# A change to a kernel

A Trainium2 kernel in raw Bass for eight cores. Each change is traced through the code before it is run; then its result is given, and at the end why.

## The inputs

From the reference program:

~~~python
kernel_name = 'mk_macaron_d2_jaxref_1024_60a23d'
~~~

The reference program's inputs, by name, type and shape, before any split over the cores:

~~~text
L0_attn_resid: float32 [8, 2048, 1024]
L0_attn_norm_w: float32 [1024]
L0_attn_skip_w: float32 [2048, 1024]
L0_attn_in_w: float32 [2048, 1024]
L0_attn_conv_w: float32 [2048, 4]
L0_attn_conv_b: float32 [2048]
L0_attn_wd1: float32 [64, 2048]
L0_attn_wd2: float32 [2048, 64]
L0_attn_wd2_b: float32 [2048]
L0_attn_wb: float32 [16, 2048]
L0_attn_wc: float32 [16, 2048]
L0_attn_A_log: float32 [2048, 16]
L0_attn_W_D: float32 [2048]
L0_attn_out_w: float32 [1024, 2048]
L0_ffn_w_freq_real: float32 [1024, 1024]
L0_ffn_w_freq_imag: float32 [1024, 1024]
L0_ffn_bias: float32 [1024]
L1_attn_w_qkv: float32 [1024, 3072]
L1_attn_b_qkv: float32 [3072]
L1_attn_w_proj: float32 [1024, 1024]
L1_attn_b_proj: float32 [1024]
L1_attn_bias_table: float32 [225, 16]
L1_ffn_W_r: float32 [1024, 1024]
L1_ffn_W_k: float32 [1024, 1024]
L1_ffn_W_v: float32 [1024, 1024]
L1_ffn_mu_r: float32 [1024]
L1_ffn_mu_k: float32 [1024]
~~~

## The kernel

This version passes the check below. Parts that the changes do not touch are left out, as marked.

~~~python
import collections
import contextlib
import numpy as np
import ml_dtypes
import concourse.bass as bass
import concourse.mybir as mybir
from concourse.bass_utils import run_bass_kernel_spmd
F32 = mybir.dt.float32
BF16 = mybir.dt.bfloat16
AF = mybir.ActivationFunctionType
ALU = mybir.AluOpType
AX = mybir.AxisListType
NPBF = ml_dtypes.bfloat16
D = 1024
T = 2048
E = 2048
NC = 8
EPS = 1e-5
CW = (416, 416, 416, 416, 384)
C0 = (0, 416, 832, 1248, 1664)
TBW = (104, 104, 104, 104, 96)
LO5 = (8, 0, 0, 0, 0)
W5 = (408, 416, 416, 416, 392)
W6 = (408, 416, 416, 416, 393)
NCH = 5
WMAX = 416
NSLOT = 7
Phase = collections.namedtuple("Phase", "kind c units o lo w sub")
def attn_blocks(c):
    return [(b * 104, min(104, W5[c] - b * 104)) for b in range(4)]
def list_phases():
    out = []
    count = collections.Counter()
    def add(kind, c, units, lo, width, sub=""):
        out.append(Phase(kind, c, units, count[kind], lo, width, sub))
        count[kind] += 1
    def front(c):
        n = CW[c]
        add("LD", c, 8, 0, n)
        add("NM", c, 8, 0, n, "plainF")
        add("FF", c, 16, 0, n, "F")
        add("NM", c, 9, 0, n, "rms")
        add("IN", c, 38, 0, n)
        add("BC", c, 3, 0, n)
        add("DL", c, 20, 0, n)
# ... lines 46 to 71 left out
PHASES, STAGES = list_phases()
S_TAIL = 10
S_TOK = 256 + S_TAIL
def unit_times(ph, u):
    k = ph.kind
    if k == "NM":
        return (1.0, 0.1) if u < 4 else (1.2, 1.2)
    if k == "RK":
        return (2.0, 0.0 if u < 16 else 1.55)
    return {"LD": (1.1, 0.0), "FF": (2.0, 0.35), "IN": (2.0, 2.2), "BC": (1.0, 0.0),
            "DL": (1.75, 1.15), "OU": (2.0, 0.3), "QK": (1.85, 0.0), "VV": (2.6, 0.0),
            "AT": (1.9, 1.0), "PJ": (2.0, 0.65)}[k]
def make_plan():
    plan = []
    for st, (i0, i1) in enumerate(STAGES):
        c = st - 1
        times = [unit_times(p, u) for p in PHASES[i0:i1] for u in range(p.units)]
        if not 0 <= c < NCH:
            plan += [(c, 0)] * len(times)
            continue
# ... lines 92 to 98 left out
        for x in want:
            run += x
            upto = min(S_TOK, int(round(run)))
            plan.append((c, upto - done))
            done = upto
        assert done == S_TOK
    return plan
PLAN = make_plan()
def build_program():
    nc = bass.Bass("TRN2", target_bir_lowering=False)
    def din(name, shape, dt=F32):
        return nc.dram_tensor(name, shape, dt, kind="ExternalInput").ap()
    def scratch(name, shape, dt):
        return nc.dram_tensor(name, shape, dt, kind="Internal").ap()
    x_in = din("x_in", [D, T])
    out_t = nc.dram_tensor("out", [D, T], F32, kind="ExternalOutput").ap()
    CC = din("CC", [D, D], BF16)
    SS = din("SS", [D, D], BF16)
# ... lines 117 to 119 left out
    W_ALL = din("W_ALL", [52, 128, 2048])
# ... lines 121 to 131 left out
    Q_OH = din("Q_OH", [225, 64], BF16)
    EW24 = din("EW24", [24, 104], BF16)
    BK16 = din("BK16", [16, 16, 104], BF16)
    IDN = din("IDN", [128, 128], BF16)
# ... lines 136 to 138 left out
    U_IN, U_OUT, U_RKV, U_QKV, U_PJ = 0, 16, 24, 36, 48
# ... lines 140 to 149 left out
    with contextlib.ExitStack() as st_:
        EE = st_.enter_context
        def sb(name, shape, dt=F32):
            return EE(nc.sbuf_tensor(name, shape, dt))
        def sem(name):
            return EE(nc.semaphore(name))
        AR_N = 26816
        arena = sb("arena", [128, AR_N])
        a_off = [0]
        def carve(words):
            a0 = a_off[0]
            a_off[0] += words
            assert a_off[0] <= AR_N, a_off
            return arena[:, a0:a0 + words]
# ... lines 164 to 174 left out
        f_Cb, f_Sb, f_Wr, f_Wi, f_P, f_Q = (
            arena[:, 4096 * k:4096 * k + 4096].bitcast(BF16) for k in range(6))
        xF = sb("xF", [128, 8, WMAX])
        xG = sb("xG", [128, 8, 420])
        bAB = sb("bAB", [128, 16, WMAX], BF16)
        bA, bB = bAB[:, 0:8, :], bAB[:, 8:16, :]
# ... lines 181 to 185 left out
        rb = xnb
        stg = sb("stg", [128, 4, 420])
        s1, s2, s3 = sb("s1", [128, 420]), sb("s2", [128, 420]), sb("s3", [128, 420])
        yraw = sb("yraw", [128, 2, WMAX], BF16)
        ones_k = sb("ones_k", [128, 128], BF16)
# ... lines 191 to 227 left out
        smx = sb("smx", [128, 2, 4])
        cast_buf = [dflat[:, 0:4096].bitcast(BF16).rearrange("p (u m) -> p u m", m=2048),
                    xG.rearrange("p c t -> p (c t)")[:, 0:3072].bitcast(BF16)
                    .rearrange("p (u m) -> p u m", m=2048),
                    bAB.rearrange("p c t -> p (c t)")[:, 0:6144]
                    .rearrange("p (u m) -> p u m", m=2048)]
        cin = [dtb[:, k, :] for k in (0, 1)]
        acc = [dtb[:, k, :] for k in (2, 3)]
        tcv = [dtb[:, k, :] for k in (4, 5)]
        tsk = [dtb[:, k, :] for k in (6, 7)]
        sgs = [dtb[:, 8, 208 * k:208 * k + 208].bitcast(BF16) for k in (0, 1)]
        est = [dtb[:, k, :] for k in (0, 1)]
        dls = [dtb[:, k, :] for k in (2, 3, 4, 5)]
        dxs = [dtb[:, 6, 208 * k:208 * k + 208].bitcast(BF16) for k in (0, 1)]
        dxt = [dtb[:, 7 + 2 * k, 0:256].bitcast(BF16) for k in (0, 1)]
        xls = [dtb[:, k, :] for k in (0, 1, 2, 3)]
        pex = [dtb[:, k, 0:416].rearrange("p (h t) -> p h t", h=4) for k in (0, 1)]
        pbf = [dtb[:, 2, 208 * k:208 * k + 208].bitcast(BF16).rearrange("p (h t) -> p h t", h=4)
               for k in (0, 1)]
        ptb = [dtb[:, 3, 208 * k:208 * k + 208].bitcast(BF16).rearrange("p (h t) -> p h t", h=4)
               for k in (0, 1)]
        bk = [EE(nc.psum_tensor(f"bk{i}", [128, 512], F32)) for i in range(3)]
        bs = [EE(nc.psum_tensor(f"bs{i}", [128, 512], F32)) for i in range(4)]
        by = EE(nc.psum_tensor("by", [128, 512], F32))
        i_c, i_g, i_v, i_a, i_p, i_q = (sem(n) for n in ("i_c", "i_g", "i_v", "i_a", "i_p", "i_q"))
        f_c, f_l, f_m, f_e, f_n, f_o, f_s = (
            sem(n) for n in ("f_c", "f_l", "f_m", "f_e", "f_n", "f_o", "f_s"))
        cl = [sem(f"cl{k}") for k in range(3)]
        cs = [sem(f"cs{k}") for k in range(3)]
        wl = [sem(f"wl{k}") for k in range(NSLOT)]
        x_up = sem("x_up")
        xf_l, xg_l, xf_s = sem("xf_l"), sem("xg_l"), sem("xf_s")
        o_s = sem("o_s")
        st_c = sem("st_c")
        st_p = sem("st_p")
        ln_s, ln_v, ln_l, ln_r, ln_d, ln_n = (
            sem(n) for n in ("ln_s", "ln_v", "ln_l", "ln_r", "ln_d", "ln_n"))
        rm_q, rm_l, rm_r, rm_x, rm_p = (sem(n) for n in ("rm_q", "rm_l", "rm_r", "rm_x", "rm_p"))
        mx_0, mx_d, mx_k, mx_z = sem("mx_0"), sem("mx_d"), sem("mx_k"), sem("mx_z")
        ff_p = sem("ff_p")
        ip_p, ip_s, sg_v, cv_v, cv_t, x1_v, d1_p = (
            sem(n) for n in ("ip_p", "ip_s", "sg_v", "cv_v", "cv_t", "x1_v", "d1_p"))
        ip_c, ip_h = sem("ip_c"), sem("ip_h")
        st_sg = [sem("st_sg0"), sem("st_sg1")]
        st_x1 = sem("st_x1")
        bc_e, bc_p, bc_b, bc_d, st_cc = (sem(n) for n in ("bc_e", "bc_p", "bc_b", "bc_d", "st_cc"))
        dl_p, dl_e, dl_l, dl_x, dl_t, dl_o = (
            sem(n) for n in ("dl_p", "dl_e", "dl_l", "dl_x", "dl_t", "dl_o"))
        st_dl = [sem(f"st_dl{k}") for k in range(4)]
        st_dx = [sem(f"st_dx{k}") for k in range(2)]
        ou_p = sem("ou_p")
        rk_p, rk_t, rk_k, rk_s, rk_v = (sem(n) for n in ("rk_p", "rk_t", "rk_k", "rk_s", "rk_v"))
        qk_p, qk_e, vv_p, vv_e = (sem(n) for n in ("qk_p", "qk_e", "vv_p", "vv_e"))
        at_s, at_m, at_e, at_u, at_r, at_w, at_t, at_c, at_o, at_y = (
            sem(n) for n in ("at_s", "at_m", "at_e", "at_u", "at_r", "at_w", "at_t", "at_c",
                             "at_o", "at_y"))
        pj_p = sem("pj_p")
        cy_v = sem("cy_v")
        s_l = [sem("s_l0"), sem("s_l1")]
        s_cr = sem("s_cr")
        s_b, s_e, s_h, s_hc, s_z, s_y, s_yr, s_g = (
            sem(n) for n in ("s_b", "s_e", "s_h", "s_hc", "s_z", "s_y", "s_yr", "s_g"))
        free_before = {}
        bank_of = {}
        freed = [None, None, None]
        def use_bank(key, b, by_sem, value):
            free_before[key] = freed[b]
            bank_of[key] = b
            freed[b] = (by_sem, value)
        units_of = []
        ring_at = {}
        def use_unit(key, src, by_sem, value, at):
            ring_at[key] = len(units_of)
            units_of.append((src, by_sem, value, at))
        up_base = {}
        n_up = n_nm = at_unit = 0
        for ph in PHASES:
            k, o = ph.kind, ph.o
            if k in ("FF", "OU", "PJ", "RK"):
                up_base[k, o] = n_up
                n_up += 8
            if k in ("LD", "FF", "OU", "PJ"):
                use_bank(("mean", n_nm), 2, ln_n, 8 * (n_nm + 1))
            if k == "NM":
                use_bank(("sq", o), 0, ln_n, 8 * (o + 1))
                n_nm += 1
            for m in range(16 if k in ("FF", "OU") else 0):
                if m < 8:
                    use_bank((k, o, m), (1, 0)[m % 2], x_up, up_base[k, o] + m + 1)
                    if k == "FF":
                        use_unit((k, o, m), ("M", m), ff_p, 8 * o + m + 1, at_unit + 2 * m + 1)
                    else:
                        use_unit((k, o, m), ("W", U_OUT + m), ou_p, 8 * o + m + 1,
                                 at_unit + 2 * m + 1)
            if k == "IN":
                use_bank(("d1", o), 2, bc_e, o + 1)
                for m in range(16):
                    use_bank((k, o, m, 0), 1, ip_c, 16 * o + m + 1)
                    use_bank((k, o, m, 1), 0, sg_v, 16 * o + m + 1)
                    use_unit((k, o, m), ("W", U_IN + m), ip_p, 32 * o + 2 * m + 2,
                             at_unit + 2 * m + 1)
            if k == "BC":
                use_bank((k, o), 1, bc_b, o + 1)
            if k == "DL":
                for m in range(16):
                    use_bank((k, o, m), (0, 1)[m % 2], dl_e, 16 * o + m + 1)
                    use_bank((k, o, m, "t"), 2, dl_o, 16 * o + m + 1)
            if k == "RK":
                for m in range(24):
                    if m == 16 and ph.sub == "a":
                        use_bank(("mean", n_nm), 2, ln_n, 8 * (n_nm + 1))
                    if m < 8:
                        use_bank((k, o, m), (1, 0, 2)[m % 3], rk_t, 8 * o + m + 1)
                    elif m < 16:
                        use_bank((k, o, m), (1, 0, 2)[m % 3], rk_k, 8 * o + m - 8 + 1)
                    else:
# ... lines 344 to 370 left out
        def wait_bank(e, key):
            if free_before[key] is not None:
                e.wait_ge(free_before[key][0], free_before[key][1])
            return bk[bank_of[key]]
        def wait_unit(e, key):
            u = ring_at[key]
            e.wait_ge(wl[u % NSLOT], 16 * (u // NSLOT + 1))
            return ring[u % NSLOT]
        def pe_mean(e, nm, m, width, go=None):
            if m == 0:
                wait_bank(e, ("mean", nm))
            e.wait_ge(st_c, 8 * nm + m + 1)
            e.matmul(out=bk[2][:, 0:width], lhsT=ones_k[:, :], rhs=bA[:, m, 0:width],
                     start=m == 0, stop=m == 7)
        def pe_load(e, ph, nm):
            for m in range(8):
                if m >= 3:
                    pe_mean(e, nm, m - 3, ph.w)
                yield
# ... lines 390 to 403 left out
        def pe_ffn(e, ph, nm):
            o, n = ph.o, ph.w
            for m in range(8):
                b = wait_bank(e, (ph.kind, o, m))
                wv = wait_unit(e, (ph.kind, o, m)).rearrange("p (h c m) -> p h c m", h=2, c=8)
                for hl in range(2):
                    for kc in range(8):
                        if m == 0 and hl == 0:
                            e.wait_ge(ln_n, 8 * (nm - 1) + kc + 1)
                        h = e.matmul(out=b[:, 0:n], lhsT=wv[:, hl, kc, :], rhs=bC[:, kc, 0:n],
                                     start=hl == 0 and kc == 0, stop=hl == 1 and kc == 7)
# ... lines 415 to 420 left out
        def pe_in(e, ph, nm):
            o, n = ph.o, ph.w
            for m in range(19):
                if m < 16:
                    wv = wait_unit(e, ("IN", o, m)).rearrange("p (h c m) -> p h c m", h=2, c=8)
                for hl in range(2):
                    if m < 16:
                        b = wait_bank(e, ("IN", o, m, 1 - hl))
                        for kc in range(8):
                            if m == 0 and hl == 0:
                                e.wait_ge(ln_n, 8 * (nm - 1) + kc + 1)
                            h = e.matmul(out=b[:, 0:n], lhsT=wv[:, 1 - hl, kc, :],
                                         rhs=bC[:, kc, 0:n], start=kc == 0, stop=kc == 7)
# ... lines 434 to 445 left out
        def pe_bc(e, ph):
            o, tb = ph.o, TBW[ph.c]
            yield
            e.wait_ge(bc_e, o + 1)
            b = wait_bank(e, ("BC", o)).bitcast(BF16)
            for k in range(4):
                h = e.transpose(out=b[0:tb, 96 * k:96 * k + 96], in_=dbc[:, tb * k:tb * k + tb],
                                identity=idn[0:96, 0:96])
            h.then_inc(bc_p, 1)
            yield
            yield
# ... lines 457 to 489 left out
        def pe_mix(e, ph, nm):
            o, n = ph.o, ph.w
            for m in range(24):
# ... lines 493 to 504 left out
                h.then_inc(rk_p, 1)
                if m >= 19 and ph.sub == "a":
                    pe_mean(e, nm, m - 19, W5[ph.c])
                yield
        def pe_qk(e, ph, nm):
            o, n = ph.o, ph.w
            for m in range(16):
                b = wait_bank(e, ("QK", o, m))
                wv = wait_unit(e, ("QK", o, m // 2)).rearrange("p (h c m) -> p h c m", h=2, c=8)
                for kc in range(8):
                    if m == 0:
                        e.wait_ge(ln_n, 8 * (nm - 1) + kc + 1)
                    h = e.matmul(out=b[:, 0:n], lhsT=wv[:, m % 2, kc, :], rhs=bC[:, kc, 0:n],
                                 start=kc == 0, stop=kc == 7)
                h.then_inc(qk_p, 1)
                yield
# ... lines 521 to 581 left out
        def pe_proj(e, ph, nm):
            o, n = ph.o, ph.w
            for m in range(8):
                b = wait_bank(e, ("PJ", o, m))
                wv = wait_unit(e, ("PJ", o, m // 2)).rearrange("p (h c m) -> p h c m", h=2, c=8)
                for kc in range(8):
                    h = e.matmul(out=b[:, 0:n], lhsT=wv[:, m % 2, kc, :], rhs=bC[:, kc, 0:n],
                                 start=kc == 0, stop=kc == 7)
                h.then_inc(pj_p, 1)
                if m >= 3:
                    pe_mean(e, nm, m - 3, W6[ph.c])
                yield
        def pe_layers(e):
            nm = 0
            for ph in PHASES:
                k = ph.kind
                if k == "LD":
                    yield from pe_load(e, ph, nm)
                if k == "NM":
                    yield from pe_norm(e, ph)
                    nm += 1
# ... lines 603 to 622 left out
        def pe_scan(e, c):
            n, tb = CW[c], TBW[c]
            for t in range(S_TOK):
# ... lines 626 to 649 left out
                                     start=(j + q) % 16 == 0, stop=(j + q) % 16 == 15)
                    h.then_inc(s_y, 1)
                yield
        def act_stat(e, x, nm, m, lo, width, sem_in, value):
            e.wait_ge(sem_in, value)
            e.copy(out=bA[:, m, 0:width], in_=x[:, m, lo:lo + width])
            e.activation(out=bB[:, m, 0:width], in_=x[:, m, lo:lo + width],
                         func=AF.Square).then_inc(st_c, 1)
        def wait_front_done(e, fronts):
            if fronts:
                e.wait_ge(dl_x, 16 * fronts)
                e.wait_ge(st_x1, 256 * fronts)
        def wait_front_stored(e, fronts):
            if fronts:
                for k in range(4):
                    e.wait_ge(st_dl[k], 64 * fronts)
                for k in range(2):
                    e.wait_ge(st_dx[k], 128 * fronts)
                    e.wait_ge(st_sg[k], 128 * fronts)
        def act_load(e, ph, nm, fronts):
            wait_front_done(e, fronts)
            for m in range(8):
                act_stat(e, xF, nm, m, 0, ph.w, xf_l, 16 * (ph.c + 1))
                yield
        def act_norm(e, ph, last_up):
            o, n = ph.o, ph.w
            if last_up is not None:
                act_stat(e, xF if ph.sub == "rms" else xG, o, 7, ph.lo, n, x_up, last_up)
            yield
            yield
            e.wait_ge(st_p, o + 1)
            e.activation(out=s1[:, 0:n], in_=bk[2][:, 0:n], func=AF.Square).then_inc(ln_s, 1)
            yield
            e.wait_ge(ln_v, o + 1)
            e.activation(out=s3[:, 0:n], in_=s2[:, 0:n], func=AF.Ln,
                         bias=csts[:, 0:1]).then_inc(ln_l, 1)
            e.wait_ge(ln_l, o + 1)
            e.activation(out=bk[0][:, 0:n], in_=s3[:, 0:n], func=AF.Exp,
                         scale=-0.5).then_inc(ln_r, 1)
            yield
            if ph.sub == "rms":
                e.wait_ge(rm_q, 2 * (ph.c + 1))
                e.activation(out=s3[:, 0:n], in_=s1[:, 0:n], func=AF.Ln,
                             bias=csts[:, 0:1]).then_inc(rm_l, 1)
                e.wait_ge(rm_l, ph.c + 1)
                e.activation(out=s3[:, 0:n], in_=s3[:, 0:n], func=AF.Exp,
                             scale=-0.5).then_inc(rm_r, 1)
            for _ in range(ph.units - 4):
                yield
        def act_resid16(e, ph, nm, x, lo, width, fronts):
            for u in range(16):
                if u == 2 and ph.kind == "OU":
                    wait_front_done(e, fronts)
                if u >= 2 and u % 2 == 0:
                    act_stat(e, x, nm, u // 2 - 1, lo, width, x_up,
                             up_base[ph.kind, ph.o] + u // 2)
                yield
        def act_in(e, ph, nm):
            o, n = ph.o, ph.w
            e.wait_ge(rm_p, 8 * (o + 1))
            e.wait_ge(ln_n, 8 * nm)
            for m in range(19):
                if m < 16:
                    b = bk[bank_of["IN", o, m, 1]]
                    e.wait_ge(ip_p, 32 * o + 2 * m + 1)
                    e.activation(out=tsk[m % 2][:, 0:n], in_=b[:, 0:n], func=AF.Tanh,
                                 scale=0.5).then_inc(ip_s, 1)
                if 1 <= m <= 16:
                    e.wait_ge(cv_v, 4 * (16 * o + m))
                    if m >= 3:
                        e.wait_ge(x1_v, 16 * o + m - 2)
                    e.activation(out=tcv[(m - 1) % 2][:, 0:n], in_=acc[(m - 1) % 2][:, 0:n],
                                 func=AF.Tanh).then_inc(cv_t, 1)
                yield
                if m < 16:
                    b = bk[bank_of["IN", o, m, 0]]
                    if m >= 2:
                        e.wait_ge(cv_v, 4 * (16 * o + m - 1))
                    e.copy(out=cin[m % 2][:, 0:3], in_=cvc[:, m, :]).then_inc(ip_h, 1)
                    e.wait_ge(ip_p, 32 * o + 2 * m + 2)
                    e.copy(out=cin[m % 2][:, 3:3 + n], in_=b[:, 0:n])
                    e.wait_ge(ip_h, 16 * o + m + 1)
                    e.copy(out=cvc[:, m, :], in_=b[:, n - 3:n]).then_inc(ip_c, 1)
                yield
        def act_bc(e, ph):
            o, tb = ph.o, TBW[ph.c]
            e.wait_ge(d1_p, o + 1)
            if o:
                e.wait_ge(st_cc, 16 * o)
            e.copy(out=dbc[:, 0:ph.w], in_=bk[2][0:96, 0:ph.w]).then_inc(bc_e, 1)
            yield
            e.wait_ge(bc_p, o + 1)
            b = bk[bank_of["BC", o]].bitcast(BF16)
            e.copy(out=btT[ph.c % 2][0:tb, :, :],
                   in_=b[0:tb, 0:384].rearrange("p (k j) -> p k j", k=4)).then_inc(bc_b, 1)
            yield
            yield
        def act_delta(e, ph):
            o, n, tb = ph.o, ph.w, TBW[ph.c]
            for u in range(20):
# ... lines 750 to 762 left out
                if 0 <= j < 16:
                    b = bk[2].bitcast(BF16)
                    e.wait_ge(dl_t, 16 * o + j + 1)
                    if 8 * o + j // 2:
                        e.wait_ge(st_dx[j % 2], 16 * (8 * o + j // 2))
                    e.copy(out=dxt[j % 2][0:tb, :], in_=b[0:tb, 0:512]).then_inc(dl_o, 1)
                yield
        def act_mix(e, ph, nm):
            o, n = ph.o, ph.w
            for m in range(24):
# ... lines 773 to 775 left out
                if m < 8:
                    e.activation(out=rb[:, m, 0:n], in_=b[:, 0:n], func=AF.Tanh,
                                 scale=0.5).then_inc(rk_t, 1)
                elif m < 16:
                    if m >= 10:
                        e.wait_ge(rk_s, 8 * o + m - 9)
                    e.activation(out=stg[:, 2 + m % 2, 0:n], in_=b[:, 0:n],
                                 func=AF.Relu).then_inc(rk_k, 1)
                if 9 <= m <= 16:
                    e.wait_ge(rk_k, 8 * o + m - 8)
                    e.activation(out=bC[:, m - 9, 0:n], in_=stg[:, 2 + (m - 1) % 2, 0:n],
                                 func=AF.Square).then_inc(rk_s, 1)
                if m >= 17 and ph.sub == "a":
                    act_stat(e, xG, nm, m - 17, LO5[ph.c], W5[ph.c], x_up,
                             up_base["RK", o] + m - 16)
                yield
        def act_qk(e, ph):
            o, n = ph.o, ph.w
            for m in range(16):
                b = bk[bank_of["QK", o, m]]
                e.wait_ge(qk_p, 16 * o + m + 1)
                if m < 8:
                    e.activation(out=bA[:, m, 0:n], in_=b[:, 0:n], func=AF.Identity,
                                 scale=csts[:, 1:2], bias=qb[:, m:m + 1]).then_inc(qk_e, 1)
                else:
                    e.activation(out=bB[:, m - 8, 0:n], in_=b[:, 0:n], func=AF.Identity,
                                 bias=qb[:, m:m + 1]).then_inc(qk_e, 1)
                yield
        def act_vv(e, ph):
            o = ph.o
            blocks = attn_blocks(ph.c)
            for m in range(8):
# ... lines 808 to 810 left out
                for k in range(2):
                    t0, nb = blocks[2 * (m % 2) + k]
                    h = e.copy(out=bD[0:nb, 2 * (m % 2) + k, 256 * vu:256 * vu + 256],
                               in_=b[0:nb, 256 * k:256 * k + 256])
                h.then_inc(vv_e, 1)
                yield
        def act_att(e, ph):
# ... lines 818 to 820 left out
            for u in range(36):
                g = u // 2 - 2
                if g >= 0 and u % 2 == 1:
                    t0, nb = blocks[g // 4]
                    hp, h0 = 64 * (g % 2), 4 * (g % 4 // 2)
                    e.wait_ge(at_o, 16 * o + g + 1)
                    e.copy(out=bC[hp:hp + 64, h0:h0 + 4, t0:t0 + nb],
                           in_=bk[1][hp:hp + 64, 0:416].rearrange("p (h t) -> p h t", h=4)
                           [:, :, 0:nb]).then_inc(at_y, 1)
                if g >= 0 and u % 2 == 0:
                    t0, nb = blocks[g // 4]
                    e.wait_ge(at_t, 16 * o + g + 1)
                    e.copy(out=ptb[g % 2][0:nb, :, 0:nb],
                           in_=tpb[0:nb, 0:416].rearrange("p (h t) -> p h t", h=4)
                           [:, :, 0:nb]).then_inc(at_c, 1)
# ... lines 836 to 848 left out
        def act_proj(e, ph, nm):
            for m in range(8):
                if m >= 1:
                    act_stat(e, xG, nm, m - 1, LO5[ph.c], W6[ph.c], x_up,
                             up_base["PJ", ph.o] + m)
                yield
        def act_layers(e):
            nm = fronts = 0
            last_up = None
            for ph in PHASES:
                k = ph.kind
                if k == "LD":
                    yield from act_load(e, ph, nm, fronts)
                    last_up = None
                if k == "NM":
                    yield from act_norm(e, ph, last_up)
                    nm += 1
                if k == "FF":
                    yield from act_resid16(e, ph, nm, xF if ph.sub == "F" else xG, ph.lo, ph.w,
                                           fronts)
                if k == "OU":
                    yield from act_resid16(e, ph, nm, xG, ph.lo, ph.w, fronts)
                if k == "IN":
                    yield from act_in(e, ph, nm)
# ... lines 873 to 896 left out
                        e.wait_ge(s_l[r], 64 * ((16 * c + ET) // 2 + 1))
                    if k >= 4:
                        e.wait_ge(s_h, k - 3)
                    e.activation(out=abar[:, k % 4, 0:n], in_=rec_dl[r][:, 0:n], func=AF.Exp,
                                 scale=Aneg[:, ET, t % 16:t % 16 + 1]).then_inc(s_e, 1)
                yield
        def dve_norm(e, ph, fronts):
            o, n, lo = ph.o, ph.w, ph.lo
            x = xF if ph.sub in ("plainF", "rms") else xG
            mix, rms = ph.sub in ("mixa", "mixb"), ph.sub == "rms"
            second = ph.sub == "mixb"
            mo = 2 * ph.c + second
            if mix or rms:
                wait_front_stored(e, fronts)
            if mix and second and ph.c == 0:
                e.wait_ge(x_up, up_base["PJ", 0] + 8)
                e.tensor_copy(out=x4[:, :, :], in_=xG[:, :, 8:9])
            yield
            if mix:
                if ph.c == 0:
                    e.memset(xnb[:, :, 0:1], 0.0).then_inc(mx_0, 1)
                else:
                    e.tensor_copy(out=xnb[:, :, 0:1],
                                  in_=(pv_b if second else pv_a)[:, :, :]).then_inc(mx_0, 1)
            yield
            e.wait_ge(st_p, o + 1)
            e.wait_ge(ln_s, o + 1)
            e.tensor_tensor(out=s2[:, 0:n], in0=bk[0][:, 0:n], in1=s1[:, 0:n],
                            op=ALU.subtract).then_inc(ln_v, 1)
            yield
            yield
            e.wait_ge(ln_r, o + 1)
            if rms:
                e.tensor_tensor(out=s1[:, 0:n], in0=s2[:, 0:n], in1=bk[0][:, 0:n],
                                op=ALU.mult).then_inc(rm_q, 1)
                e.wait_ge(rm_q, 2 * ph.c + 1)
                e.tensor_tensor(out=s1[:, 0:n], in0=s1[:, 0:n], in1=bk[0][:, 0:n],
                                op=ALU.mult).then_inc(rm_q, 1)
            for i in range(11):
                if i < 8:
                    if i >= 2:
                        e.wait_ge(rm_x if rms else ln_n, 8 * (ph.c if rms else o) + i - 1)
                    e.tensor_tensor(out=stg[:, i % 2, 0:n], in0=x[:, i, lo:lo + n],
                                    in1=bk[2][:, 0:n], op=ALU.subtract).then_inc(ln_d, 1)
                j = i - 1
                if 0 <= j < 8:
                    e.wait_ge(ln_d, 8 * o + j + 1)
                    if rms:
                        if j >= 4:
                            e.wait_ge(rm_p, 8 * ph.c + j - 3)
                        e.tensor_tensor(out=xls[j % 4][:, 0:n], in0=stg[:, j % 2, 0:n],
                                        in1=bk[0][:, 0:n], op=ALU.mult).then_inc(rm_x, 1)
                    else:
                        dst = xnb[:, j, 1:1 + n] if mix else bC[:, j, 0:n]
                        e.tensor_tensor(out=dst, in0=stg[:, j % 2, 0:n], in1=bk[0][:, 0:n],
                                        op=ALU.mult).then_inc(ln_n, 1)
                j = i - 2
                if rms and 0 <= j < 8:
                    if j == 0:
                        e.wait_ge(rm_r, ph.c + 1)
                    e.wait_ge(rm_x, 8 * ph.c + j + 1)
                    e.scalar_tensor_tensor(out=bC[:, j, 0:n], in0=xls[j % 4][:, 0:n],
                                           scalar=nwc[:, j:j + 1], in1=s3[:, 0:n],
                                           op0=ALU.mult, op1=ALU.mult).then_inc(ln_n, 1)
                if mix and 0 <= j < 8:
                    if j == 0:
                        e.wait_ge(mx_0, mo + 1)
                    e.wait_ge(ln_n, 8 * o + j + 1)
                    if j >= 2:
                        e.wait_ge(mx_k, 8 * mo + j - 1)
                    e.tensor_tensor(out=stg[:, 2 + j % 2, 0:n], in0=xnb[:, j, 1:1 + n],
                                    in1=xnb[:, j, 0:n], op=ALU.subtract).then_inc(mx_d, 1)
                if mix and i == 9:
                    e.tensor_copy(out=(pv_b if second else pv_a)[:, :, :], in_=xnb[:, :, n:n + 1])
                j = i - 3
                if mix and 0 <= j < 8:
                    e.wait_ge(mx_d, 8 * mo + j + 1)
                    e.scalar_tensor_tensor(out=bA[:, j, 0:n], in0=stg[:, 2 + j % 2, 0:n],
                                           scalar=murc[:, j:j + 1], in1=xnb[:, j, 0:n],
                                           op0=ALU.mult, op1=ALU.add)
                    e.scalar_tensor_tensor(out=bB[:, j, 0:n], in0=stg[:, 2 + j % 2, 0:n],
                                           scalar=mukc[:, j:j + 1], in1=xnb[:, j, 0:n],
                                           op0=ALU.mult, op1=ALU.add).then_inc(mx_k, 1)
                if i in (1, 3, 5) or (rms and i == 7):
                    yield
            if mix and second and ph.c == 4:
# ... lines 983 to 988 left out
        def dve_ffn(e, ph):
            o, n, lo = ph.o, ph.w, ph.lo
            x = xF if ph.sub == "F" else xG
            for m in range(8):
                yield
                e.wait_ge(ff_p, 8 * o + m + 1)
                e.scalar_tensor_tensor(out=x[:, m, lo:lo + n],
                                       in0=bk[bank_of["FF", o, m]][:, 0:n],
                                       scalar=fbias[:, m:m + 1], in1=x[:, m, lo:lo + n],
                                       op0=ALU.add, op1=ALU.add).then_inc(x_up, 1)
                yield
# ... lines 1000 to 1029 left out
        def dve_delta(e, ph):
            o, n = ph.o, ph.w
            for u in range(20):
                j = u - 1
                if 0 <= j < 16:
                    e.wait_ge(dl_l, 16 * o + j + 1)
                    if j >= 2:
                        e.wait_ge(dl_t, 16 * o + j - 1)
                    e.tensor_tensor(out=dxs[j % 2][:, 0:n], in0=dls[j % 4][:, 0:n],
                                    in1=bAB[:, j, 0:n], op=ALU.mult).then_inc(dl_x, 1)
                yield
        def dve_out(e, ph):
            o, n, lo = ph.o, ph.w, ph.lo
            for m in range(8):
                if m == 0:
                    e.wait_ge(xg_l, 16 * (ph.c + 1))
                    if ph.c:
                        e.tensor_copy(out=xG[:, :, 0:4], in_=xcar[:, :, :])
                    if ph.c == 4:
                        e.tensor_copy(out=xG[:, :, 388:392], in_=x03[:, :, :])
                        e.tensor_copy(out=xG[:, :, 392:393], in_=x4[:, :, :])
                yield
                e.wait_ge(ou_p, 8 * o + m + 1)
                e.tensor_tensor(out=xG[:, m, lo:lo + n], in0=bk[bank_of["OU", o, m]][:, 0:n],
                                in1=xG[:, m, lo:lo + n], op=ALU.add).then_inc(x_up, 1)
                yield
        def dve_mix(e, ph):
            o, n, lo = ph.o, ph.w, ph.lo
            for m in range(24):
                if m >= 16:
                    e.wait_ge(rk_p, 24 * o + m + 1)
                    e.scalar_tensor_tensor(out=stg[:, m % 2, 0:n], in0=rb[:, m - 16, 0:n],
                                           scalar=1.0, in1=bk[bank_of["RK", o, m]][:, 0:n],
                                           op0=ALU.add, op1=ALU.mult).then_inc(rk_v, 1)
                    e.wait_ge(rk_v, 8 * o + m - 15)
                    e.scalar_tensor_tensor(out=xG[:, m - 16, lo:lo + n], in0=stg[:, m % 2, 0:n],
                                           scalar=0.25, in1=xG[:, m - 16, lo:lo + n],
                                           op0=ALU.mult, op1=ALU.add).then_inc(x_up, 1)
                if m == 23 and ph.sub == "a" and ph.c == 0:
                    e.wait_ge(x_up, up_base["RK", o] + 8)
                    e.tensor_copy(out=x03[:, :, :], in_=xG[:, :, 4:8])
                if m == 23 and ph.sub == "b" and ph.c < 4:
                    e.tensor_copy(out=xcar[:, :, :], in_=xG[:, :, 416:420]).then_inc(cy_v, 1)
                yield
        def dve_att(e, ph):
# ... lines 1075 to 1101 left out
        def dve_proj(e, ph):
            o, n, lo = ph.o, ph.w, ph.lo
            for m in range(8):
                e.wait_ge(pj_p, 8 * o + m + 1)
                e.scalar_tensor_tensor(out=xG[:, m, lo:lo + n],
                                       in0=bk[bank_of["PJ", o, m]][:, 0:n],
                                       scalar=pbias[:, m:m + 1], in1=xG[:, m, lo:lo + n],
                                       op0=ALU.add, op1=ALU.add).then_inc(x_up, 1)
                yield
        def idle(ph):
            for _ in range(ph.units):
                yield
        def dve_layers(e):
            fronts = 0
            for ph in PHASES:
                k = ph.kind
                if k in ("LD", "BC", "QK", "VV"):
                    yield from idle(ph)
                if k == "NM":
                    yield from dve_norm(e, ph, fronts)
                if k == "FF":
# ... lines 1123 to 1133 left out
                    yield from dve_att(e, ph)
                if k == "PJ":
                    yield from dve_proj(e, ph)
        def dve_scan(e, c):
            n = CW[c]
            for t in range(S_TOK):
                j = t - 3
                if 0 <= j < 256:
                    k, ET = 256 * c + j, j // 16
                    if j == 0 and c:
                        e.wait_ge(s_hc, 128 * c)
                    e.wait_ge(s_e, k + 1)
                    e.wait_ge(s_b, k // 2 + 1)
                    if k >= 6:
                        e.wait_ge(s_z, (k - 6) // 2 + 1)
                    e.tensor_tensor_scan(out=hring[:, k % 6, 0:n], data0=abar[:, k % 4, 0:n],
                                         data1=bs[k % 4][:, 0:n],
                                         initial=hcar[:, ET, j % 16:j % 16 + 1], op0=ALU.mult,
                                         op1=ALU.add).then_inc(s_h, 1)
                if t >= 23 and t % 16 == 7:
                    ET = t // 16 - 1
                    u = 16 * c + ET
                    e.wait_ge(s_y, 8 * (u + 1))
                    if u >= 2:
                        e.wait_ge(s_g, u - 1)
                    e.scalar_tensor_tensor(out=yraw[:, u % 2, 0:n], in0=rec_xs[u % 2][:, 0, 0:n],
                                           scalar=WDh[:, ET:ET + 1], in1=by[:, 0:n],
                                           op0=ALU.mult, op1=ALU.add).then_inc(s_yr, 1)
                yield
        def pool_layers(e):
            for ph in PHASES:
                if ph.kind == "NM" and ph.sub == "rms":
                    for u in range(9):
                        if u >= 5:
                            for j in (2 * (u - 5), 2 * (u - 5) + 1):
                                e.wait_ge(rm_x, 8 * ph.c + j + 1)
                                e.tensor_tensor(out=xF[:, j, 0:ph.w], in0=xF[:, j, 0:ph.w],
                                                in1=xls[j % 4][:, 0:ph.w],
                                                op=ALU.add).then_inc(rm_p, 1)
                        yield
                elif ph.kind == "BC":
                    tb = TBW[ph.c]
                    yield
                    yield
                    e.wait_ge(bc_b, ph.o + 1)
                    for k in range(4):
                        e.tensor_tensor(out=diagb[ph.c % 2][0:tb, :, tb * k:tb * k + tb],
                                        in0=idn[0:tb, 0:tb].unsqueeze(1).broadcast_to((tb, 16, tb)),
                                        in1=btT[ph.c % 2][0:tb, k, 64:80].unsqueeze(2)
                                        .broadcast_to((tb, 16, tb)),
                                        op=ALU.mult).then_inc(bc_d, 1)
                    yield
                else:
                    yield from idle(ph)
        def pool_scan(e, c):
            n = CW[c]
            for t in range(S_TOK):
                if t >= 24 and t % 16 == 8:
                    u = 16 * c + t // 16 - 1
                    e.wait_ge(s_yr, u + 1)
                    if u >= 18:
                        e.wait_ge(ou_p, 8 * ((u - 18) // 16 + 1))
                    e.tensor_tensor(out=ygr[:, u % 18, 0:n], in0=yraw[:, u % 2, 0:n],
                                    in1=rec_xs[u % 2][:, 1, 0:n], op=ALU.mult).then_inc(s_g, 1)
                j = t - 6
                if j >= 0 and j % 2 == 0 and j < 256:
                    k, ET = 256 * c + j, j // 16
                    if j == 0:
                        e.wait_ge(s_cr, 16 * (c + 1))
                    e.wait_ge(s_h, k + 2)
                    e.tensor_copy(out=hcar[:, ET, j % 16:j % 16 + 2],
                                  in_=hring[:, k % 6:k % 6 + 2, n - 1]).then_inc(s_hc, 1)
                    if k >= 4:
                        e.wait_ge(s_y, (k - 4) // 2 + 1)
                    e.tensor_tensor(out=zring[:, k % 4:k % 4 + 2, 0:n],
                                    in0=hring[:, k % 6:k % 6 + 2, 0:n],
                                    in1=crep[:, j % 16:j % 16 + 2, 0:n],
                                    op=ALU.mult).then_inc(s_z, 1)
                yield
        def sp_weights(e, step, at):
            while at < len(units_of):
                if at >= NSLOT:
# ... lines 1216 to 1218 left out
                    e.wait_ge(by_sem, value)
                kind, k = units_of[at][0]
                if kind == "M":
                    src = scr_M[k].rearrange("p h m -> p (h m)")
                else:
# ... lines 1224 to 1227 left out
        def sp_load_back(e, c):
            e.wait_ge(xf_s, 16 * (c + 1))
            if c:
                e.wait_ge(o_s, 32 * c)
                e.wait_ge(cy_v, c)
            e.dma_start(out=xG[:, :, 4:4 + CW[c]], in_=scr_x[c][:, :, 0:CW[c]]).then_inc(xg_l, 16)
        def sp_layers(e):
            for ph in PHASES:
                k, c, o, n = ph.kind, ph.c, ph.o, ph.w
                if k == "LD":
                    for u in range(8):
                        if u == 4 and c >= 1:
                            sp_load_back(e, c - 1)
                        yield
                elif k == "OU" and c == 4:
                    sp_load_back(e, 4)
                    yield from idle(ph)
                elif k == "IN":
                    e.wait_ge(rm_p, 8 * (c + 1))
                    e.dma_start(out=scr_x[c][:, :, 0:n], in_=xF[:, :, 0:n]).then_inc(xf_s, 16)
                    for u in range(38):
                        m = u // 2
# ... lines 1250 to 1258 left out
                        yield
                elif k == "BC":
                    yield
                    e.wait_ge(bc_e, o + 1)
                    e.dma_start(out=scr_c[c, :, 0:n], in_=dbc[80:96, 0:n]).then_inc(st_cc, 16)
                    yield
                    yield
                elif k == "DL":
                    for u in range(20):
                        j = u - 1
# ... lines 1269 to 1277 left out
                        if u == 19 and c < 4:
                            e.wait_ge(xf_s, 16 * (c + 1))
                            e.dma_start(out=xF[:, :, 0:CW[c + 1]],
                                        in_=x_in3[:, :, C0[c + 1]:C0[c + 1] + CW[c + 1]]
                                        ).then_inc(xf_l, 16)
                        yield
                elif k == "RK" and ph.sub == "b":
                    for u in range(24):
                        if u in (21, 23):
# ... lines 1287 to 1289 left out
                            if c == 0:
                                e.dma_start(out=out3[:, cs, 5:412], in_=xG[:, cs, 9:416]).then_inc(o_s, 16)
                            elif c < 4:
                                t0 = C0[c] - 4
                                e.dma_start(out=out3[:, cs, t0:t0 + 416],
                                            in_=xG[:, cs, 0:416]).then_inc(o_s, 16)
                            else:
                                e.dma_start(out=out3[:, cs, 1660:2048],
                                            in_=xG[:, cs, 0:388]).then_inc(o_s, 16)
                        yield
                    if c == 4:
                        e.dma_start(out=out3[:, :, 0:5], in_=xG[:, :, 388:393],
                                    allow_slow_non_contiguous=True).then_inc(o_s, 16)
                        e.wait_ge(o_s, 16 * 11)
                else:
                    yield from idle(ph)
        def sp_record(e, c, ET):
            u, n, tb = 16 * c + ET, CW[c], TBW[c]
            q = u % 2
            if u >= 2:
                e.wait_ge(s_g, u - 1)
            e.dma_start(out=rec_dx[q][0:tb, :], in_=scr_dx[c, ET, 0:tb, :]).then_inc(s_l[q], 16)
            e.dma_start(out=rec_dl[q][:, 0:n], in_=scr_dl[c, ET, :, 0:n]).then_inc(s_l[q], 16)
            e.dma_start(out=rec_xs[q][:, 0, 0:n], in_=scr_x1[c, ET, :, 0:n]).then_inc(s_l[q], 16)
            e.dma_start(out=rec_xs[q][:, 1, 0:n], in_=scr_sg[c, ET, :, 0:n]).then_inc(s_l[q], 16)
# ... lines 1315 to 1332 left out
        def barrier(e, me, k):
            e.drain().then_inc(bar[me], 1)
            for other in ("sp", "pool", "act", "dve", "pe"):
                if other != me:
                    e.wait_ge(bar[other], k)
        def sp_init(e):
# ... lines 1339 to 1359 left out
            for dst, src in cst:
                e.dma_start(out=dst, in_=src, allow_slow_non_contiguous=True).then_inc(i_c, 16)
            e.dma_start(out=xF[:, :, 0:CW[0]], in_=x_in3[:, :, 0:CW[0]]).then_inc(xf_l, 16)
            e.wait_ge(i_a, 2)
            e.dma_start(out=scr_sm[:, :], in_=bias8[:, :]).then_inc(i_q, 16)
# ... lines 1365 to 1379 left out
        I_C = 16 * 18
# ... lines 1381 to 1403 left out
        def dve_init(e):
# ... lines 1405 to 1428 left out
            for k in range(16):
                e.wait_ge(f_e, 32 + k + 1)
                oc, dh = k // 2, k % 2
                e.scalar_tensor_tensor(
# ... lines 1433 to 1435 left out
                    in1=f_Mh.rearrange("p (k m) -> p k m", k=8)[:, 4 * dh:4 * dh + 4,
                                                                128 * oc:128 * oc + 128],
                    op0=ALU.mult, op1=ALU.subtract).then_inc(f_o, 1)
        def act_init(e):
            e.wait_ge(i_c, I_C)
            e.activation(out=Aneg[:, :, :], in_=Aneg[:, :, :], func=AF.Exp)
            e.copy(out=bt_a[:, 0, :], in_=bt_f[:, 0, :])
            e.copy(out=bt_a[0:97, 1, :], in_=bt_f[0:97, 1, :]).then_inc(i_a, 1)
            e.wait_ge(i_p, 1)
            e.copy(out=bias8[:, :], in_=bk[0][0:64, 0:16]).then_inc(i_a, 1)
            for g in range(48):
                st, k = g // 16, g % 16
# ... lines 1448 to 1553 left out
        def _(e):
            pe_init(e)
            barrier(e, "pe", 1)
            layers, scan = pe_layers(e), None
            for step, (c, tokens) in enumerate(PLAN):
                next(layers)
                if step == 0 or PLAN[step - 1][0] != c:
                    scan = pe_scan(e, c) if 0 <= c < NCH else None
                for _ in range(tokens):
                    next(scan)
    return nc
def host_prep(inputs):
# ... lines 1566 to 1570 left out
    WS = 8
# ... lines 1572 to 1579 left out
    OH = np.zeros((225, 64), NPBF)
# ... lines 1581 to 1583 left out
    EW = np.zeros((24, 104), NPBF)
# ... lines 1585 to 1587 left out
    BK = np.full((16, 16, 104), -32768.0, NPBF)
    for x in range(13):
        BK[x, :, x * 8:x * 8 + 8] = 0.0
    def get(name):
        return np.asarray(inputs[name], f32)
    def rows_of(w, parts):
        k, m = w.shape
        u = w.reshape(k // 128, 128, m // (128 * parts), parts, 128).transpose(2, 1, 3, 0, 4)
        return u.reshape(u.shape[0], 128, parts * k)
# ... lines 1597 to 1627 left out
def kernel(**inputs):
    in_maps = host_prep(inputs)
    nc = build_program()
    res = run_bass_kernel_spmd(nc, in_maps, core_ids=list(range(NC)))
    outs = [np.ascontiguousarray(np.asarray(r["out"]).T) for r in res.results]
    return np.stack(outs, axis=0)
~~~

## The check

Each version is built for the chip and then run in the instruction-level simulator with its race detector on. The run must end, and the outputs must be finite and agree with the reference within bounds. A version can fail by a data race, a semaphore race, a deadlock, NaN or inf, wrong values, a read of memory that it has not written, or a refusal by the build. The simulator fills memory that was never written with NaN and refuses most reads of bytes that still belong to an earlier tile. The race detector takes semaphore waits and drains, with what follows from them, as order. Queue order serves between TensorE's matmuls and transposes, except in the row-tile case below; on another engine it does not order a compute instruction's write after an earlier compute instruction's read, whatever the distance. It also counts as data races, when nothing orders them, two engines on one PSUM bank and 32-partition quadrant, reads included; two matmuls from different row tiles of one tiling mode into one bank and quadrant; and two Pool instructions in which different Q7 cores both read or both write the same 16 partitions, the cores being counted from each operand's start partition. A wait on an engine's compute instruction covers its earlier compute instructions. Most reads of SBUF or PSUM bytes last written under another tensor's name are refused, padding included.

## Change 1, to the kernel above

~~~diff
--- before.py
+++ after.py
@@ -264,6 +264,7 @@
             sem(n) for n in ("ln_s", "ln_v", "ln_l", "ln_r", "ln_d", "ln_n"))
         rm_q, rm_l, rm_r, rm_x, rm_p = (sem(n) for n in ("rm_q", "rm_l", "rm_r", "rm_x", "rm_p"))
         mx_0, mx_d, mx_k, mx_z = sem("mx_0"), sem("mx_d"), sem("mx_k"), sem("mx_z")
+        ln_m, ln_e = sem("ln_m"), sem("ln_e")
         ff_p = sem("ff_p")
         ip_p, ip_s, sg_v, cv_v, cv_t, x1_v, d1_p = (
             sem(n) for n in ("ip_p", "ip_s", "sg_v", "cv_v", "cv_t", "x1_v", "d1_p"))
@@ -300,6 +301,11 @@
             ring_at[key] = len(units_of)
             units_of.append((src, by_sem, value, at))
         up_base = {}
+        d_ahead, e_ahead = [0], [0]
+        for ph in PHASES:
+            if ph.kind == "NM":
+                d_ahead.append(d_ahead[-1] + (8 if ph.sub == "rms" else 4))
+                e_ahead.append(e_ahead[-1] + (0 if ph.sub == "rms" else 4))
         n_up = n_nm = at_unit = 0
         for ph in PHASES:
             k, o = ph.kind, ph.o
@@ -686,6 +692,9 @@
             e.wait_ge(ln_l, o + 1)
             e.activation(out=bk[0][:, 0:n], in_=s3[:, 0:n], func=AF.Exp,
                          scale=-0.5).then_inc(ln_r, 1)
+            if ph.sub != "rms":
+                e.wait_ge(ln_r, o + 1)
+                e.copy(out=s3[:, 0:n], in_=bk[2][:, 0:n]).then_inc(ln_m, 1)
             yield
             if ph.sub == "rms":
                 e.wait_ge(rm_q, 2 * (ph.c + 1))
@@ -933,14 +942,19 @@
                 e.tensor_tensor(out=s1[:, 0:n], in0=s1[:, 0:n], in1=bk[0][:, 0:n],
                                 op=ALU.mult).then_inc(rm_q, 1)
             for i in range(11):
-                if i < 8:
+                if i < 8 and (rms or i % 2 == 0):
                     if i >= 2:
                         e.wait_ge(rm_x if rms else ln_n, 8 * (ph.c if rms else o) + i - 1)
                     e.tensor_tensor(out=stg[:, i % 2, 0:n], in0=x[:, i, lo:lo + n],
                                     in1=bk[2][:, 0:n], op=ALU.subtract).then_inc(ln_d, 1)
                 j = i - 1
                 if 0 <= j < 8:
-                    e.wait_ge(ln_d, 8 * o + j + 1)
+                    if rms:
+                        e.wait_ge(ln_d, d_ahead[o] + j + 1)
+                    elif j % 2 == 0:
+                        e.wait_ge(ln_d, d_ahead[o] + j // 2 + 1)
+                    else:
+                        e.wait_ge(ln_e, e_ahead[o] + j // 2 + 1)
                     if rms:
                         if j >= 4:
                             e.wait_ge(rm_p, 8 * ph.c + j - 3)
@@ -1170,6 +1184,19 @@
                                 e.tensor_tensor(out=xF[:, j, 0:ph.w], in0=xF[:, j, 0:ph.w],
                                                 in1=xls[j % 4][:, 0:ph.w],
                                                 op=ALU.add).then_inc(rm_p, 1)
+                        yield
+                elif ph.kind == "NM":
+                    o, n, lo = ph.o, ph.w, ph.lo
+                    x = xF if ph.sub == "plainF" else xG
+                    for u in range(8):
+                        i = 2 * u - 7
+                        if i > 0:
+                            if i == 1:
+                                e.wait_ge(ln_m, e_ahead[o] // 4 + 1)
+                            else:
+                                e.wait_ge(ln_n, 8 * o + i - 1)
+                            e.tensor_tensor(out=stg[:, 1, 0:n], in0=x[:, i, lo:lo + n],
+                                            in1=s3[:, 0:n], op=ALU.subtract).then_inc(ln_e, 1)
                         yield
                 elif ph.kind == "BC":
                     tb = TBW[ph.c]
~~~

### Trace

1. Inventory of the diff, in order.
   - Two semaphores are added, `ln_m` and `ln_e`.
   - `d_ahead` and `e_ahead` are prefix counts over NM phases: 8 and 0 for "rms", 4 and 4 for any other.
   - `act_norm`, non-rms: after Exp, a wait on `ln_r`, then a copy of `bk[2]` into `s3`, which increments `ln_m`.
   - `dve_norm`: for non-rms only even `i` subtract on the Vector engine, into `stg[:, 0]`, and the waits on `ln_d` and `ln_e` use the new prefixes.
   - `pool_layers`: odd `i` subtract on Pool, reading `x[:, i]` and `s3`, writing `stg[:, 1]`, incrementing `ln_e`.

2. Counts. Suppose phase o=0 is plainF, so `d_ahead[0]=0` and `e_ahead[0]=0`. The Vector engine increments `ln_d` at i=0,2,4,6, giving 1..4. The consumers j=0,2,4,6 wait for `j // 2 + 1` = 1,2,3,4. Pool increments `ln_e` at i=1,3,5,7, giving 1..4, and j=1,3,5,7 wait for 1..4. If o=1 is rms, `d_ahead[1]=4`; its eight subtracts bring `ln_d` to 5..12 and its waits are `4 + j + 1` = 5..12. At o=2, `d_ahead=12` and `e_ahead=4`; first waits are 13 and 5. `ln_m` gains one per non-rms phase, and `e_ahead[o] // 4 + 1` gives 1 at o=0 and 2 at o=2. Each of the three semaphores has a single incrementing engine. The counts agree.

3. Can the shared loop hang? Vector yields put i=0,1 in unit 4, i=2,3 in unit 5, i=4,5 in unit 6 and i=6..10 in unit 7. Pool emits i=1 in unit 4, i=3 in unit 5, i=5 in unit 6 and i=7 in unit 7. Pool i=3 waits `ln_n` at 8o+2, made by j=1 at Vector i=2, which needs `ln_e` from Pool i=1. Pool i=7 waits 8o+6, made by j=5 at Vector i=6; then j=7 at i=8 needs Pool i=7. Each need points to an earlier link, so no cycle appears in these lines. Unit counts of the mix phases are in the left-out part of `list_phases`; whether they equal Pool's 8 yields is not settled here.

4. `stg[:, 1]` on Pool. Does its first write collide with an earlier Vector read, such as `dve_mix` using `stg[:, m % 2]`? Pool i=1 waits `ln_m`; ACT's copy follows its wait on `ln_v`; the Vector instruction behind `ln_v` comes after that earlier work, and a wait covers an engine's earlier instructions. For i=3 the old value is read by j=1, whose `ln_n` count 8o+2 is exactly the wait. Reuse after i=7, by the Vector engine or by Pool in a later phase, comes after the Vector engine has waited on `ln_e` for j=7. Ordered.

5. `s3` on ACT. Ln writes it, Exp reads it, and the copy overwrites it. `e.wait_ge(ln_r, o + 1)` stands between Exp and the copy, so the write after read on the same engine is ordered. The next phase's Ln waits on `ln_v`, issued by the Vector engine after it waited for the last `ln_e`, so Pool's four reads are finished. Pool reads bytes written by the copy under the same name, gated by `ln_m`.

6. Operand legality. Pool's inputs `x[:, i, lo:lo + n]` and `s3[:, 0:n]` and its output are all SBUF, so the rule that GpSimd cannot touch PSUM is kept. The mean had to be moved to SBUF for that, which is why ACT copies it. `x[:, 1]` was last written by the Vector engine or a load before `ln_v`; the statistics read the same data. Later writers of `x` follow the Vector engine's `ln_e` waits.

7. Now the copy's source. Is ACT's read of `bk[2]` apart from every other engine's access to that bank? ACT's stream is Exp with `.then_inc(ln_r, 1)`, then `e.wait_ge(ln_r, o + 1)`, then `e.copy(out=s3[:, 0:n], in_=bk[2][:, 0:n])`. The Vector stream is `e.wait_ge(ln_r, o + 1)`, then for a plain phase directly i=0: `e.tensor_tensor(out=stg[:, i % 2, 0:n], in0=x[:, i, lo:lo + n], in1=bk[2][:, 0:n], ...)`. Both are released by the same increment of `ln_r`, and both read bank 2 on all 128 partitions, columns 0 to 415 when n=416.

8. Does anything order those two? The Vector stream never waits on `ln_m`. Its i=0 subtract carries no wait (`if i >= 2`). The wait on `ln_e` comes at j=1, that is at i=2; within that iteration the even subtract for i=2 is issued before the j=1 wait, and it waits only `ln_n` at 8o+1, which j=0 supplies. So i=0 and i=2 both read bank 2 with no edge from ACT's copy. From i=4 on, `ln_n` at 8o+3 implies j=1, hence `ln_e`, hence `ln_m`. In the other direction ACT waits for nothing that the Vector engine does after `ln_v`. The pair is unordered both ways.

9. Do two reads count? The Trainium skill's PSUM page says that two engines on one bank and 32-partition quadrant at once collide, ScalarE reads against VectorE reads included. The check counts the same. Before the change, ACT read `bk[2]` in `act_norm` only through Square, closed by `ln_s`, which the Vector engine waits for; after `ln_r`, ACT did not touch the bank here.

10. Bank 2's next TensorE user waits on `ln_n` at 8(o+1), which implies `ln_e` and `ln_m`, so the copy is finished by then. That place closes.

11. Weighing. Counts, ring reuse, `s3` lifetime and the handshake hold in the printed lines. The copy of the mean and the Vector subtracts of i=0 and i=2 read one PSUM bank with nothing between them, already in the first plain NM phase, on every schedule. The values themselves would be right, and no cycle was found, so the forecast is a report of a PSUM bank conflict as a data race.

Verdict before the run: it fails with a data race (chance of passing: 4 in 100).

### Result

The version failed with a data race.

~~~text
PsumBankConflict: PSUM bank conflict (core 0): DVE READ(bk2) and the earlier Activation READ(bk2) both use PSUM bank 2, partitions 0-31, and nothing orders them: the earlier instruction is Activation instruction #72 and engine DVE is only synchronized with Activation instructions through #71.
Prior Instruction I-5345 : ACT TensorCopy out=[dt.float32@s3_set:[[420, 128], [1, 416]]] in=[dt.float32@bk2_set:[[512, 128], [1, 416]]]  update:S[ln_m]++1
Current Instruction I-12198 : DVE TensorTensor out=[dt.float32@stg_set:[[1680, 128], [1, 416]]] in=[dt.float32@xF_set:[[3328, 128], [1, 416]], dt.float32@bk2_set:[[512, 128], [1, 416]]] op=AluOpType.subtract  update:S[ln_d]++1
~~~

## Trying a fix

Steps 7 and 8 found this fault: Activation instruction #72 (I-5345) is the added copy of `bk[2]` into `s3`, and I-12198 is DVE's i=0 subtract from the same bank. DVE knows Activation only through #71, the Exp behind `ln_r`. The non-rms Vector branch has to wait for `ln_m` too.

~~~diff
--- before.py
+++ after.py
@@ -942,4 +942,6 @@
                 e.tensor_tensor(out=s1[:, 0:n], in0=s1[:, 0:n], in1=bk[0][:, 0:n],
                                 op=ALU.mult).then_inc(rm_q, 1)
+            if not rms:
+                e.wait_ge(ln_m, e_ahead[o] // 4 + 1)
             for i in range(11):
                 if i < 8 and (rms or i % 2 == 0):
~~~

`ln_m` gains one per non-rms phase, so `e_ahead[o] // 4 + 1` is this phase's copy. All even subtracts now follow it, while the copy needs nothing from DVE after `ln_v`, so no cycle arises. Rms phases make no copy and do not wait. Bank 2 returns to TensorE only after `ln_n`. The remaining risk is a clash over `s3` or `stg[:, 1]`, or a unit count, in left-out lines; the printed orders look closed. Chance of passing: 88 in 100.

The patched version passed the check.

The run confirms that the wait cures the fault in the simulator; the patched version was not run on a chip. It gives up only the overlap of ACT's copy with the early Vector subtracts, which was the conflict itself, and the offload to Pool stays. The cause says "DVE's i=0 subtract"; the message shows no index, but i=0 is the first of the two.

## Why change 1 failed

The rule is the check's: two engines on one PSUM bank and quadrant need an order, reads included. Before the change, ACT's Square was the read of `bk[2]` to be kept apart here, and the Vector engine waited for `ln_s`.

On hardware the failing version's result could be wrong: the Trainium skill's PSUM page reports that overlapping ScalarE and VectorE reads of one bank and quadrant raise `PSUM_COLLISION` and mostly return wrong data.

The trace in hindsight. The forecast before the first run was right. Steps 7 and 8 decided it, and both hold.

Counts in step 2 hold: 1 to 4, then 5 to 12, then first waits of 13 and 5. Step 8's claim that i=4 is covered through `ln_n` at 8o+3 also holds.

Step 3 left Pool's eight yields against the unit counts of the mix phases open, because `list_phases` is partly left out; the pass of the patched version, which keeps those yields, settles for the simulator that they cause no failure.

To carry over. When a change adds an engine's read of a PSUM bank, check that waits, direct or through other engines, order it against every other engine's access to the same bank and quadrant, since two reads there also conflict. Two waits on the same semaphore release both engines and do not order them.
